# A change to a kernel

A Trainium2 kernel in raw Bass. Each change is traced through the code before it is run; then its result is given, and at the end why.

## The inputs

The reference program's inputs, by name, type and shape:

~~~text
x: float32 [16, 256, 320]
ctx_2048: float32 [16, 256, 512]
fside_S_0: float32 [256]
L0_xattn_Wq: float32 [320, 320]
L0_xattn_Wk: float32 [512, 320]
L0_xattn_Wv: float32 [512, 320]
L0_xattn_Wk_ip: float32 [512, 320]
L0_xattn_Wv_ip: float32 [512, 320]
L0_xattn_Wout: float32 [320, 320]
L0_xattn_bout: float32 [320]
L1_xattn_W_q: float32 [320, 320]
L1_xattn_W_k: float32 [512, 320]
L1_xattn_W_v: float32 [512, 320]
L1_xattn_W_k_ip: float32 [512, 320]
L1_xattn_W_v_ip: float32 [512, 320]
L1_xattn_W_out: float32 [320, 320]
L1_xattn_b_out: float32 [320]
~~~

## The kernel

This version passes the check below. Parts that the changes do not touch are left out, as marked.

~~~python
from contextlib import ExitStack
import concourse.bass as bass
from concourse import mybir
F32 = mybir.dt.float32
F32R = mybir.dt.float32r
I32 = mybir.dt.int32
ALU = mybir.AluOpType
ACT = mybir.ActivationFunctionType
AX = mybir.AxisListType
B, S, C, CD, H, D = 16, 256, 320, 512, 20, 16
T = 256
HG = 4
NGRP = H // HG
SLOT = 32
CK, CC = 112, (0, 112, 208)
TWICE = 3 * CK - C
CO, TWICE_O = (0, 112, 209), 3 * CK - C - 1
MT = [(0, 112), (112, 112), (224, 96)]
OF_GROUP = ((0,), (0, 1), (1,), (1, 2), (2,))
KC = CD // 128
Q_PARTS = (0, 1, 0)
K_PARTS = (0, 0, 1)
KQ, KM = 65, 65
STACKS = 2 * len(Q_PARTS)
LEAD, ROWS = 11, 2
SCALE = float(D) ** -0.5
EPS = 1e-12
ROOT_STEPS, ROOT_SEED = 12, float(0x5f3759df)
NP = 8
S1, G1 = B * H, B * NGRP
T0, T1 = -2 * H, 2 * S1 + 4 * H
NT0, NI0, NV0, TRK0 = 77, T - 77, D + 1, KM + 4
NT, NI, NV, TRK1 = T - 4, 4, D + 6, KM + 2
N2 = NT - 128
NIP = B * NI
NS, NZ = 4, 6
AT0 = dict(q=(-9, -5, -1), k=(-8, -4, 0), spill=(-7, -3, 1), x_in=-22, xts=-14, c_in=-15, cts=-1, tl=2, norm=3, g0=3, tpt=4,
           sem=6, v=(10, 14, 18), xb_in=53, pv_out=HG + 2, sum_in=46, rec=48, rs_out=50, rows_in=(52, 54, 56), mul=(54, 56, 58), hi=(55, 57, 59), lo=(56, 58, 60), om=(64, 67), y=(65, 68), yt=(72, 73), out=69, out_t=74)
AT1 = dict(q=(0, 4, 9), k=(1, 5, 10), spill=(2, 6, 11), x_in=-22, xts=-9, c_in=-15, ctn=-4, cts=-2, v=(6, 8), gr=(12, 13), gl=(13, 14),
           kbd=9, scm=17, vip_in=38, vip=46, cmb=48, rs=((48, 49, 50, 51, 52, 53), (48, 49, 50, 51, 52, 53)), inv=56, f0=60, f2=61, sub=64, tx=65, sum=68, f1=71,
           ptt=72, hst=(74, 76), htl=(75, 77), om=(78, 82), y=(79, 83), out=84, xb_in=66)
NORM, ONCE = -9, -6
ROOTS = tuple(range(2 * H, 2 * H + 32, 4))
FILL0, WV0, WO0 = 4 - H, (-7 - H, -3 - H), -8
WQ_IN, WQ_HI, WQ_LO = S1 - 39, S1 - 35, S1 - 34
WK_IN, WK_HI, WK_LO = S1 - 38, S1 - 33, S1 - 32
WV_IN, WV_HI, WV_LO = S1 - 28, S1 - 24, S1 - 23
WO_IN, WO_HI, WO_LO = S1 + 28, S1 + 32, S1 + 33
MASKS_IN, SMALL, PADS, SEL_IN = S1 - 21, S1 - 19, S1 - 30, S1 - 16
ONES_OF = (S1 - 18, S1 + 2)
def of0(t, off):
    b, r = divmod(t - off, H)
    return b + 1 if r == 0 and 0 <= b + 1 < B else None
def of1(t, off):
    return of0(t - S1, off)
def both(t, off0, off1):
    return [b for b in (of0(t, off0), None if of1(t, off1) is None else B + of1(t, off1)) if b is not None]
def due_group(t, off, lo=0, hi=2 * G1):
    g, r = divmod(t - off, HG)
    return g if r == 0 and lo <= g < hi else None
def stacked(b):
    return 16 * STACKS * b + (16 if b > B else 0)
def mrows(g):
    return 16 * (g // 2 + 1)
class Ring:
    def __init__(self, banks):
        self.banks, self.freed, self.until, self.bank = banks, [None] * len(banks), [T0] * len(banks), {}
    def take(self, key, freed, until, among):
        n = min(range(among), key=lambda i: self.until[i])
        free, self.freed[n], self.until[n] = self.freed[n], freed, until
        self.bank[key] = self.banks[n]
        return self.bank[key], free
def product(e, out, pairs):
    for n, (lhs, rhs) in enumerate(pairs):
        ins = e.matmul(out, lhs, rhs, start=(n == 0), stop=(n == len(pairs) - 1))
    return ins
def product3(e, out, lhs, rhs, cut_l, cut_r, chunks):
    return product(e, out, [(cut_l(lhs[i], c), cut_r(rhs[j], c)) for c in range(chunks) for i, j in ((0, 0), (1, 0), (0, 1))])
def semaphores(nc, ctx, names):
    return {n: ctx.enter_context(nc.semaphore("s_" + n)) for n in names.split()}
def whole(w_dr):
    return w_dr.rearrange("(k p) n -> p k n", p=128)
def build(nc, ctx, a, parts_h, sel_h, rows_h, vall, pv_h, sums_h, x1, x1_t, out):
    def tiles(stack):
        def sb(name, shape, dt=F32):
            return stack.enter_context(nc.sbuf_tensor(name, shape, dt))
        def pair(name, shape):
            return sb(name + "H", shape, F32R), sb(name + "L", shape, F32R)
        return sb, pair
    with ExitStack() as raw:
        sb, _ = tiles(raw)
        WQR, WKR, WVR, WOR = ([sb(f"{n}R{i}", [128, k, C]) for i in range(2)] for n, k in (("WQ", 3), ("WK", KC), ("WV", KC), ("WO", 3)))
    sb, pair = tiles(ctx)
    WQ, WK, WV, WO = pair("WQ", [128, 3, C]), pair("WK", [128, KC, C]), pair("WV", [128, KC, C]), pair("WO", [128, 3, C])
    IDENT, MASK, HALF = sb("IDENT", [128, 128]), sb("MASK", [128, 2]), sb("HALF", [128, 8])
    XT, XTS = sb("XT", [128, 3, S]), pair("XTS", [128, 3, S])
    CT, CTS = sb("CT", [128, KC, T]), pair("CTS", [128, KC, T])
    QKF, PARTS = sb("QKF", [128, 3, 2 * S]), sb("PARTS", [128, 3, 2, 2 * S], F32R)
    QS, KS = sb("QS", [TRK0, H, S], F32R), sb("KS", [TRK0, H, T], F32R)
    MX, MN, NH = sb("MX", [128, 2, 2, 2 * HG]), sb("MN", [128, 2, 2, 4 * HG], F32R), sb("NH", [128, 2, 8 * HG])
    P, PVS = sb("P", [128, NP, 2 * S]), sb("PVS", [128, 2 * S])
    HS, HT, XB = sb("HS", [128, 2, C + 1]), pair("HT", [128, 3, S]), sb("XB", [128, 2, C])
    VB = sb("VB", [128, 2, 2, H, SLOT])
    KIP, RN = sb("KIP", [128, 3, NIP]), sb("RN", [128, 2, NIP])
    ZS = [sb(f"ZS{k}", [128, S]) for k in range(3)]
    with ExitStack() as first:
        sb, pair = tiles(first)
        with ExitStack() as raw:
            WVIR = [raw.enter_context(nc.sbuf_tensor(f"WVIR{i}", [128, KC, C], F32)) for i in range(2)]
        WVI = pair("WVI", [128, KC, C])
        VA, TA, ST = sb("VA", [NT0, 2, H, SLOT]), sb("TA", [128, 2, 2 * S]), sb("ST", [128, 2, 2 * S])
        SN, TMP = sb("SN", [128, 2, 2, NI0]), sb("TMP", [128, 2, 2, NI0])
        G0, TP, TPT, TPM = sb("G0", [NT0, T]), sb("TP", [128, 2, NT0]), sb("TPT", [NT0, S]), sb("TPM", [128, 4, 2])
        sb("in_on1", [128, 1392])
        SUMS, MASKR = sb("SUMS", [80, 2, 128]), sb("MASKR", [80, 128])
        OT, RB = sb("OT", [CK, 2, 2 * S]), sb("RB", [CK, 2, 2 * S])
        YT, IPONE = sb("YT", [128, 3, S]), sb("IPONE", [128, H])
    with ExitStack() as second:
        sb, pair = tiles(second)
        PH, KMASK, KBD = sb("PH", [128, NS, 2 * S], F32R), sb("KMASK", [128, 8, 4]), sb("KBD", [128, 3, 8, 4])
        VMASK, E21 = sb("VMASK", [80, C]), sb("E21", [128, SLOT])
        sb("in_wvi", [128, 32])
        SC, RZ = sb("SC", [128, 3, 2, 80]), sb("RZ", [128, 2, H])
        sb("in_va", [128, 118])
        VIP = sb("VIP", [80, 2, C + 1])
        PM, ZP = sb("PM", [128, 2, 2 * S]), sb("ZP", [128, 2, 2 * S])
        GH, GL = sb("GH", [128, 2, 3, 128], F32R), sb("GL", [128, 2, 3, 128], F32R)
# ... lines 128 to 130 left out
        PT, FM = sb("PT", [80, S]), sb("FM", [128, 3, 2, H])
    ZS += [PVS[:, S:2 * S]]
    def bank(name):
        return ctx.enter_context(nc.psum_tensor(name, [128, 512], F32))
    NAT = [bank(f"NAT{k}") for k in range(2)]
    TR = [bank(f"TR{k}") for k in range(2)]
    PV = bank("PV")
    ring = Ring([bank(f"MISC{k}") for k in range(2)] + [bank("GP")])
    GP = ring.banks[2]
    def take(key, freed, t, slots=None):
        return ring.take(key, freed, t + (slots or (1.3 if t < S1 else 0.8)), 3 if t < S1 - 2 else 2)
    flat = P[:, :, :].rearrange("p r n -> p (r n)")
    ki_raw, vi_raw = (flat[:, n:n + KC * C].rearrange("p (k n) -> p k n", n=C) for n in (0, KC * C))
    CIP, SQ = (flat[:, n:n + KC * NIP].rearrange("p (k n) -> p k n", n=NIP) for n in (2 * KC * C, 2 * KC * C + KC * NIP))
    ONES, VALL = flat[:, 3072:3200], flat[0:NIP, 3200:3200 + C]
# ... lines 146 to 151 left out
    FILLS, PV_OUTS = 8, HG * 16
    block = ctx.enter_context(nc.Block())
    def of_v(b):
        return 3 * min(b, B) + 2 * max(b - B, 0)
    def of_ht(b, i):
        return 3 * b + 3 if b < B else 3 * B + 2 * (b - B) + i + 1
    def heads_of(b):
        return ON1[:, b % 2, :, :].rearrange("p a (h s) -> p a h s", s=NV)
    def tr_free(e, s):
        if s >= 2:
            e.wait_ge(q["sum"] if s - 2 < S1 else q["exp"], s - 1)
    def root_step(e, b, n):
        z, y, w = NRM[:, 0, :, :], NRM[:, 1, :, :], NRM[:, 2, :, :]
        if n == 0:
            if b == 0:
                e.wait_ge(q["ht_lo"], 3 * B)
                e.wait_ge(q["pv"], G1)
            e.wait_ge(q["on"], NGRP * (b + 1))
            e.tensor_scalar(z, heads_of(b)[:, :, :, D + 5], 1e-30, None, ALU.max).then_inc(q["nrm"], 1)
            return
# ... lines 172 to 182 left out
    def parts_low(e, b, m):
        mn, w = MT[m][1], S + T if b < B else S + NT
        e.tensor_tensor(PARTS[0:mn, m, 1, 0:w], QKF[0:mn, m, 0:w], PARTS[0:mn, m, 0, 0:w].bitcast(F32), ALU.subtract).then_inc(q["qk_lo"], 1)
    @block.tensor
    def _(e):
        for t in range(T0, T1):
            g = due_group(t, HG + 5, G1)
            if g is not None:
                k, free = take(("on", g), (q["on"], g - G1 + 1), t, 0.5)
                e.wait_ge(*free)
                e.wait_ge(q["pvs"], g + 1)
                for i in range(2):
                    ins = e.transpose(k[:, i * 128:(i + 1) * 128], PVS[:, i * 128:(i + 1) * 128], IDENT[:, :])
                ins.then_inc(q["ont"], 1)
            b = of0(t, AT0["sem"])
# ... lines 198 to 314 left out
            for i, off in enumerate(AT1["hst"]):
                b = of1(t, off)
                if b is not None:
                    k, free = take(("hst", B + b, i), (q["ht_lo"], of_ht(B + b, i)), t, 1.4)
                    e.wait_ge(*free)
                    if i == 0:
                        e.wait_ge(q["tx"], b + 1)
                        e.wait_ge(q["pt"], b + 1)
                        e.wait_ge(q["vip"], b + 1)
                    for c, c0 in enumerate(CO):
                        e.matmul(k[0:CK, c * 128:(c + 1) * 128], HS[:, i, c0:c0 + CK], IDENT[:, :], start=True, stop=False, is_transpose=True)
                        ins = e.matmul(k[0:CK, c * 128:(c + 1) * 128], VIP[:, b % 2, c0:c0 + CK], PT[:, i * 128:(i + 1) * 128], start=False, stop=True)
                    ins.then_inc(q["hst"], 1)
            for i in range(2):
                for b in both(t, AT0["om"][i], AT1["om"][i]):
# ... lines 330 to 333 left out
                    if i == 0 and b == B:
                        e.wait_ge(q["w1_lo"], 4)
                    e.wait_ge(q["ht_lo"], of_ht(b, i))
                    product3(e, k[:, 0:C], HT, WO, lambda x, c: x[0:CK, c, i * 128:(i + 1) * 128],
                             lambda w, c: w[0:CK, c, :], 3).then_inc(q["om"], 1)
            for i, off in enumerate(AT0["yt"]):
                b = of0(t, off)
                if b is not None:
# ... lines 342 to 344 left out
                    for c, c0 in enumerate(CC):
                        ins = e.transpose(k[0:CK, c * 128:(c + 1) * 128], XB[:, i, c0:c0 + CK], IDENT[:, :])
                    ins.then_inc(q["yt"], 1)
            for m in range(3):
                for b in both(t, AT0["q"][m], AT1["q"][m]):
# ... lines 350 to 415 left out
            if b is not None:
                k, free = take(("scm", b), (q["sc"], b + 1), t)
                e.wait_ge(*free)
                e.wait_ge(q["kbd"], 2 * (b + 1))
                e.wait_ge(q["qk_f"], 3 * (B + b + 1))
                for i in range(2):
                    for m, (_, mn) in enumerate(MT):
                        w = mn // 4
                        ins = e.matmul(k[:, i * 80 + m * 28:i * 80 + m * 28 + w], QKF[0:mn, m, i * 128:(i + 1) * 128],
                                       KBD[0:mn, m, 0:w // 4, :], start=True, stop=True)
                ins.then_inc(q["scm"], 1)
            if t == NORM:
                k, free = take("rnm", (q["rn"], 1), t)
# ... lines 429 to 437 left out
                    ins = product(e, k[0:mn, m * NIP:(m + 1) * NIP], [(ki_raw[:, c, m0:m0 + mn], CIP[:, c, :]) for c in range(KC)])
                ins.then_inc(q["once"], 1)
                k, free = take("vall", (q["once_s"], 3), t)
                e.wait_ge(*free)
                product(e, k[0:NIP, 0:C], [(CIP[:, c, :], vi_raw[:, c, :]) for c in range(KC)]).then_inc(q["once"], 1)
    @block.scalar
    def _(e):
        e.wait_ge(q["w_q"], 48)
        e.wait_ge(q["clear"], 1)
        e.copy(WQ[0][0:CK, :, :], WQR[1][0:CK, :, :]).then_inc(q["w_hi"], 1)
        e.wait_ge(q["x_in"], 48)
        for c in range(3):
            e.copy(XTS[0][0:CK, c, :], XT[0:CK, c, :]).then_inc(q["xt_hi"], 1)
        for t in range(T0, T1):
            g = due_group(t, HG + 5, G1)
            if g is not None:
                b, hg = divmod(g - G1, NGRP)
                if b == 1 and hg == 0:
                    e.wait_ge(q["ht_lo"], 3 * B)
                    e.wait_ge(q["rs_out"], 16 * B)
                if b >= 2 and hg == 0:
                    e.wait_ge(q["tx"], b - 1)
                e.wait_ge(q["ont"], g - G1 + 1)
                e.copy(heads_of(b)[:, :, HG * hg:HG * hg + HG, :],
                       ring.bank["on", g][:, 0:256].rearrange("p (v h s) -> p v h s", v=2, s=SLOT)[:, :, :, 0:NV]).then_inc(q["on"], 1)
            for c, off in enumerate(AT0["hi"]):
                b = of0(t, off)
                if b is not None:
                    n, w = 3 * b + c, CK - c // 2
                    if c == 0:
                        if b:
                            e.wait_ge(q["om"], 2 * b)
                        else:
                            e.wait_ge(q["fill"], FILLS)
                    e.wait_ge(q["num"], 2 * n + 2)
                    e.copy(HT[0][0:w, c, :], OT[0:w, n % 2, 0:S]).then_inc(q["ht_hi"], 1)
            b = of0(t, AT0["sem"])
            if b is not None:
                if b >= 2:
                    e.wait_ge(q["mx"], H * (b - 1))
                    e.wait_ge(q["sum"], H * (b - 1))
                e.wait_ge(q["snm"], b + 1)
                e.copy(SN[:, b % 2, :, :], ring.bank["sn", b][:, 0:2 * NI0].rearrange("p (a t) -> p a t", a=2)).then_inc(q["sn"], 1)
                e.wait_ge(q["stm"], b + 1)
                e.copy(ST[:, b % 2, :], ring.bank["st", b][:, :]).then_inc(q["st"], 1)
            s = t
            if 0 <= s < 2 * S1:
# ... lines 485 to 488 left out
                if s >= NP and s % HG == 0:
                    e.wait_ge(q["pv"], (s - NP) // HG + 1)
                if s < S1:
                    e.wait_ge(q["sum"], s + 1)
                    e.activation(P[:, s % NP, :], TA[:, s % 2, :], ACT.Exp, scale=SCALE).then_inc(q["exp"], 1)
                else:
# ... lines 495 to 500 left out
            for off, lo, hi, width in ((HG + 1, 0, G1, 2 * S), (HG + 3, G1, 2 * G1, S)):
                g = due_group(t, off, lo, hi)
                if g is not None:
                    if 0 < g <= G1:
                        e.wait_ge(q["pv_out"], PV_OUTS * g)
                    elif g:
                        e.wait_ge(q["ont"], g - G1)
                    e.wait_ge(q["pv"], g + 1)
                    e.copy(PVS[:, 0:width], PV[:, 0:width]).then_inc(q["pvs"], 1)
            for m in range(3):
                for b in both(t, AT0["k"][m], AT1["k"][m]):
                    mn, k, w = MT[m][1], ring.bank["qk", b, m], S + T if b < B else S + NT
                    if b and m == 0:
# ... lines 514 to 516 left out
                        else:
                            e.wait_ge(q["scm"], b - B)
                    if b:
                        e.wait_ge(q[f"spilled{m}"], 32 * b)
# ... lines 521 to 530 left out
            if b is not None:
                if b == 0:
                    e.wait_ge(q["store_t"], 48 * B)
                else:
                    e.wait_ge(q["hst"], 2 * b)
                e.wait_ge(q["ptt"], b + 1)
                e.copy(PT[:, :], ring.bank["ptt", b][0:80, 0:S]).then_inc(q["pt"], 1)
            for i in range(2):
                b = of1(t, AT1["hst"][i])
                if b is not None:
                    e.wait_ge(q["om"], 2 * (B + b - 1) + i + 1)
                    e.wait_ge(q["hst"], 2 * b + i + 1)
                    e.copy(HT[0][0:CK, :, i * 128:(i + 1) * 128],
                           ring.bank["hst", B + b, i][0:CK, 0:384].rearrange("p (c q) -> p c q", c=3)).then_inc(q["ht_hi"], 1)
            for i, off in enumerate(AT0["yt"]):
                b = of0(t, off)
                if b is not None:
                    if b and i == 0:
                        e.wait_ge(q["store_t"], 48 * b)
                    e.wait_ge(q["yt"], 2 * b + i + 1)
                    e.copy(YT[0:CK, :, i * 128:(i + 1) * 128],
                           ring.bank["yt", b, i][0:CK, 0:384].rearrange("p (c q) -> p c q", c=3)).then_inc(q["yts"], 1)
            b = of1(t, AT1["scm"])
            if b is not None:
                if b == 0:
                    e.wait_ge(q["pv"], G1 - NGRP)
                if b >= 3:
                    e.wait_ge(q["fu"], 8 * (b - 3) + 2)
                e.wait_ge(q["scm"], b + 1)
                e.mul(SC[:, b % 3, :, :], ring.bank["scm", b][:, 0:160].rearrange("p (a n) -> p a n", a=2), SCALE).then_inc(q["sc"], 1)
            for c in range(3):
                for b in both(t, AT0["xts"] + c, AT1["xts"] + c):
# ... lines 563 to 591 left out
            if b is not None:
                e.wait_ge(*((q["stm"], b) if b else (q["g0z"], 1)))
                e.wait_ge(q["g0"], b + 1)
                e.mul(G0[:, NT0:T], ring.bank["g0", b][0:NT0, 0:NI0], 0.5).then_inc(q["g0s"], 1)
            b = of0(t, AT0["tpt"])
            if b is not None:
                e.wait_ge(q["tpt"], b + 1)
                e.copy(TPT[:, :], ring.bank["tpt", b][0:NT0, 0:S]).then_inc(q["tpts"], 1)
            for n, off in enumerate(AT0["v"]):
                b = of0(t, off)
                if b is not None:
# ... lines 603 to 606 left out
                    if b >= 2 and n == 0:
                        e.wait_ge(q["pv"], NGRP * (b - 1))
                    e.wait_ge(q["vm"], 3 * b + n + 1)
                    src = ring.bank["v", b, n][0:w_n, 0:C].rearrange("p (h d) -> p h d", d=D)
                    if n == 1:
                        e.mul(dst, src, IPONE[:, 0:1]).then_inc(q["v"], 1)
                    else:
                        e.copy(dst, src).then_inc(q["v"], 1)
# ... lines 615 to 625 left out
            for n, off in enumerate(AT1["gr"]):
                b = of1(t, off)
                if b is not None:
# ... lines 629 to 637 left out
                    if n == 0:
                        e.copy(GH[:, p, 0, :], k[:, 0:128]).then_inc(q["gh"], 1)
                        e.mul(GH[:, p, 1, 0:N2], k[:, 128:NT], 2.0).then_inc(q["gh"], 1)
                    else:
                        e.copy(GH[0:N2, p, 2, 0:N2], k[0:N2, 0:N2]).then_inc(q["gh"], 1)
# ... lines 643 to 673 left out
    def _(e):
        e.memset(WQR[1][0:TWICE, 2, :], 0.0).then_inc(q["clear"], 1)
        e.memset(WOR[1][0:TWICE_O, 2, :], 0.0).then_inc(q["clear"], 1)
        e.wait_ge(q["w_hi"], 1)
        e.tensor_tensor(WQ[1][0:CK, :, :], WQR[1][0:CK, :, :], WQ[0][0:CK, :, :].bitcast(F32), ALU.subtract).then_inc(q["w_lo"], 1)
# ... lines 679 to 683 left out
        for t in range(T0, T1):
# ... lines 685 to 701 left out
            for c, off in enumerate(AT0["lo"]):
                b = of0(t, off)
                if b is not None:
                    n, w = 3 * b + c, CK - c // 2
                    if b and c == 0:
                        e.wait_ge(q["om"], 2 * b)
                    e.wait_ge(q["ht_hi"], n + 1)
                    e.tensor_tensor(HT[1][0:w, c, :], OT[0:w, n % 2, 0:S], HT[0][0:w, c, :].bitcast(F32), ALU.subtract).then_inc(q["ht_lo"], 1)
            for i in range(2):
                b = of1(t, AT1["htl"][i])
                if b is not None:
                    b += B
                    e.wait_ge(q["om"], 2 * (b - 1) + i + 1)
                    e.wait_ge(q["ht_hi"], of_ht(b, i))
                    e.tensor_tensor(HT[1][0:CK, :, i * 128:(i + 1) * 128],
                                    ring.bank["hst", b, i][0:CK, 0:384].rearrange("p (c q) -> p c q", c=3),
                                    HT[0][0:CK, :, i * 128:(i + 1) * 128].bitcast(F32), ALU.subtract).then_inc(q["ht_lo"], 1)
            for i in range(2):
                for b in both(t, AT0["y"][i], AT1["y"][i]):
                    if i == 0:
                        e.wait_ge(q["xn_in"], 16 * (b + 1))
                    e.wait_ge(q["om"], 2 * b + i + 1)
                    e.tensor_tensor(XB[:, i, :], ring.bank["om", b, i][:, 0:C], XB[:, i, :], ALU.add).then_inc(q["y"], 1)
            s = t + LEAD
            if 0 <= s < 2 * S1:
# ... lines 727 to 770 left out
            if b is not None:
                if b == 0:
                    e.wait_ge(q["pv"], G1)
                else:
                    e.wait_ge(q["tx"], b)
                e.wait_ge(q["on"], NGRP * (b + 1))
                e.reciprocal(RZ[:, :, :], heads_of(b)[:, :, :, D]).then_inc(q["cmb"], 1)
            F = [FU[:, k, :, :].rearrange("p a (h n) -> p a h n", n=4) for k in range(5)]
            b = of1(t, AT1["inv"])
            if b is not None:
                e.wait_ge(q["nrm"], ROOT_STEPS * (b + 1))
                e.wait_ge(q["cmb"], 2 * b + 1)
                e.scalar_tensor_tensor(NRM[:, 3, :, :], RZ[:, :, :], 1.0 / EPS, NRM[:, 1, :, :], ALU.mult, ALU.min).then_inc(q["cmb"], 1)
            b = of1(t, AT1["f0"])
            if b is not None:
                e.wait_ge(q["cmb"], 2 * b + 2)
                if b:
                    e.wait_ge(q["ptt"], b)
                e.tensor_tensor(F[0], heads_of(b)[:, :, :, D + 1:D + 5], NRM[:, 3, :, :].unsqueeze(3).broadcast_to([128, 2, H, 4]),
                                ALU.mult).then_inc(q["fu"], 1)
            b = of1(t, AT1["f2"])
            if b is not None:
                if b == 0:
                    e.wait_ge(q["store_t"], 48 * B)
                e.wait_ge(q["sc"], b + 1)
                e.wait_ge(q["fu"], 8 * b + 1)
                e.tensor_tensor(FU[:, 2, :, :], FU[:, 0, :, :], SC[:, b % 3, :, :], ALU.add).then_inc(q["fu"], 1)
                e.wait_ge(q["fu"], 8 * b + 2)
                e.tensor_reduce(FM[:, 0, :, :], F[2], AX.X, ALU.max).then_inc(q["fu"], 1)
            b = of1(t, AT1["sub"])
            if b is not None:
                if b:
                    e.wait_ge(q["fexp"], b)
                e.wait_ge(q["fu"], 8 * b + 3)
                e.tensor_tensor(F[3], F[2], FM[:, 0, :, :].unsqueeze(3).broadcast_to([128, 2, H, 4]), ALU.subtract).then_inc(q["fu"], 1)
            b = of1(t, AT1["sum"])
            if b is not None:
                e.wait_ge(q["fexp"], b + 1)
                e.tensor_reduce(FM[:, 1, :, :], F[4], AX.X, ALU.add).then_inc(q["fu"], 1)
                e.wait_ge(q["fu"], 8 * b + 5)
                e.reciprocal(FM[:, 2, :, :], FM[:, 1, :, :]).then_inc(q["fu"], 1)
            b = of1(t, AT1["f1"])
# ... lines 813 to 818 left out
            if b is not None:
                if b:
                    e.wait_ge(q["hst"], 2 * b)
                e.tensor_tensor(HS[:, :, 0:C].rearrange("p a (h d) -> p a h d", d=D), heads_of(b)[:, :, :, 0:D],
                                RZ[:, :, :].unsqueeze(3).broadcast_to([128, 2, H, D]), ALU.mult).then_inc(q["tx"], 1)
            b = of1(t, AT1["kbd"])
            if b is not None:
# ... lines 826 to 829 left out
                if b:
                    e.wait_ge(q["scm"], b)
                own = KIP[:, :, NI * b:NI * b + NI]
                e.tensor_tensor(KBD[0:112, 0:2, :, :], KMASK[0:112, :, :].unsqueeze(1).broadcast_to([112, 2, 8, 4]),
                                own[0:112, 0:2, :].unsqueeze(2).broadcast_to([112, 2, 8, 4]), ALU.mult).then_inc(q["kbd"], 1)
                e.tensor_tensor(KBD[0:96, 2, :, :], KMASK[0:96, :, :], own[0:96, 2, :].unsqueeze(1).broadcast_to([96, 8, 4]),
                                ALU.mult).then_inc(q["kbd"], 1)
            b = of1(t, AT1["ctn"])
            if b is not None:
# ... lines 839 to 844 left out
            if 0 <= s < S1:
# ... lines 846 to 850 left out
                e.wait_ge(q["tr"], s + 1)
                e.tensor_tensor(TA[:, s % 2, :], TR[s % 2][:, :], ST[:, b % 2, :], ALU.add).then_inc(q["sum"], 1)
            s = t - 2 - S1
            if 0 <= s < S1:
# ... lines 855 to 871 left out
            if b is not None:
                if b == 0:
                    e.wait_ge(q["w_rest"], 4 * 16)
                e.wait_ge(q["sum_in"], 16 * (b + 1))
                if b:
                    e.wait_ge(q["rs_out"], 16 * b)
                e.reciprocal(SUMS[:, 1, :], SUMS[:, 0, :]).then_inc(q["rec"], 1)
                e.wait_ge(q["rec"], 2 * b + 1)
                e.tensor_tensor(SUMS[:, 1, :], SUMS[:, 1, :], MASKR[:, :], ALU.mult).then_inc(q["rec"], 1)
            b = of0(t, AT0["tl"])
            if b is not None:
# ... lines 883 to 896 left out
            if t == FILL0:
                e.wait_ge(q["fill0"], 2)
                e.memset(VA[:, :, :, D:D + 1], 1.0).then_inc(q["fill"], 1)
                e.wait_ge(q["w_rest"], 4 * 16)
                e.tensor_copy(VB[:, :, 0, :, D], IPONE[:, :].unsqueeze(1).broadcast_to([128, 2, H])).then_inc(q["fill"], 1)
                e.memset(VB[:, :, 1, :, D:D + 1], 1.0).then_inc(q["fill"], 1)
                e.memset(HS[:, :, C:C + 1], 1.0).then_inc(q["fill"], 1)
# ... lines 904 to 924 left out
            for p, slot in enumerate(ONES_OF):
                if t == slot:
                    e.wait_ge(q["pv"], G1 - NGRP + NGRP * p)
                    e.memset(VB[:, p, 0, :, D:D + 1], 1.0).then_inc(q["vfix"], 1)
                    e.memset(VB[96:128, p, 1, :, 0:D + 1], 0.0).then_inc(q["vfix"], 1)
# ... lines 930 to 938 left out
    def _(e):
# ... lines 940 to 942 left out
        for t in range(T0, T1):
            s = t - 2 - S1
            if 0 <= s < S1:
                if s == 0:
                    e.wait_ge(q["stm"], B)
                if s == NZ - 1:
                    e.wait_ge(q["pv_out"], PV_OUTS * G1)
                if s >= NZ:
                    e.wait_ge(q["pv"], G1 + (s - NZ) // HG + 1)
                e.wait_ge(q["zp"], s + 1)
                e.tensor_tensor(ZS[s % NZ][:, :], ZP[:, s % 2, 0:S], ZP[:, s % 2, S:2 * S], ALU.add).then_inc(q["zs"], 1)
# ... lines 954 to 959 left out
            for c, off in enumerate(AT0["mul"]):
                b = of0(t, off)
                if b is not None:
                    n, w = 3 * b + c, CK - c // 2
                    o = OT[0:w, n % 2, :]
                    e.wait_ge(q[f"rows_in{n % 2}"], 32 * (n // 2 + 1))
                    e.tensor_tensor(o, o, RB[0:w, n % 2, :], ALU.mult).then_inc(q["num"], 1)
                    e.wait_ge(q["num"], 2 * n + 1)
                    e.tensor_tensor(o[:, 0:S], o[:, 0:S], o[:, S:2 * S], ALU.add).then_inc(q["num"], 1)
# ... lines 969 to 984 left out
            if b is not None:
                e.wait_ge(q["vip_in"], 16 * (b + 1))
                e.tensor_tensor(VIP[:, b % 2, 0:C], VIP[:, b % 2, 0:C], VMASK[:, :], ALU.mult).then_inc(q["vip"], 1)
            if t == NORM:
                e.wait_ge(q["w_cip"], 16)
# ... lines 990 to 998 left out
            if t == WO_IN:
                e.wait_ge(q["om"], 2 * B)
                e.memset(WOR[1][0:TWICE_O, 2, :], 0.0).then_inc(q["clear1"], 1)
            if t == WQ_LO:
                e.wait_ge(q["w1_hi"], 1)
# ... lines 1004 to 1023 left out
            if t == S1 + 3:
                e.wait_ge(q["pv"], G1)
                e.memset(VIP[:, :, C:C + 1], 0.0).then_inc(q["ready"], 1)
    @block.sync
    def _(e):
        def load_x(b):
            for c, c0 in enumerate(CC):
                src = a["x_t"][b, c0:c0 + CK, :] if b < B else x1_t[b - B, c0:c0 + CK, :]
                e.dma_start(XT[0:CK, c, :], src).then_inc(q["x_in"], 16)
        def load_ctx(b):
            e.dma_start(CT[:, :, :], a["ctx_t"][b % B].rearrange("(k q) t -> q k t", q=128)).then_inc(q["c_in"], 16)
        def load_rows(dst, w, sem):
            for c, c0 in enumerate(CC):
                e.dma_start(dst[TWICE * (c // 2):CK, c, :], w[c0 + TWICE * (c // 2):c0 + CK, :]).then_inc(sem, 16)
        def load_out(dst, w, bias, sem):
            for c, c0 in enumerate(CC):
                e.dma_start(dst[TWICE_O * (c // 2):CK - c // 2, c, :], w[c0 + TWICE * (c // 2):c0 + CK, :]).then_inc(sem, 16)
            e.dma_start(dst[CK - 1:CK, 2, :], bias).then_inc(sem, 16)
        def spill(b, m):
            m0, mn = MT[m]
            e.wait_ge(q["qk_lo"], 3 * b + m + 1)
            for i in range(2):
                e.dma_start(parts_h[b % 2, i, :, m0:m0 + mn, :].rearrange("j r t -> r j t"),
                            PARTS[0:mn, m, :, i * S:(i + 1) * S].bitcast(F32)).then_inc(q[f"spilled{m}"], 16)
        def stack(b, hg):
            h0, h1 = HG * hg, HG * hg + HG
            for r in range(len(Q_PARTS)):
                for i, dst, parts in ((0, QS, Q_PARTS), (1, KS, K_PARTS)):
                    e.dma_start(dst[16 * r:16 * r + 16, h0:h1, :].bitcast(F32),
                                parts_h[b % 2, i, parts[r], D * h0:D * h1, :].rearrange("(h d) t -> d h t", d=D)).then_inc(q[f"stack{hg}"], 16)
        load_rows(WQR[1], a["L0_xattn_Wq"], q["w_q"])
        load_x(0)
# ... lines 1056 to 1072 left out
        e.wait_ge(q["sel_h"], 32)
        e.dma_start(KS[KM:TRK0, :, :].bitcast(F32), sel_h[0:4, :].unsqueeze(1).broadcast_to([4, H, T])).then_inc(q["sel"], 16)
        e.wait_ge(q["clear"], 3)
        e.wait_ge(q["clear_q"], 1)
        for t in range(T0, T1):
# ... lines 1078 to 1084 left out
            if g is not None:
                hg, n = g % NGRP, 2 if g < G1 else 1
                e.wait_ge(q[f"mxw{g % 2}"], mrows(g))
                e.dma_start(QS[KM:KM + 2 * n, HG * hg:HG * hg + HG, :].bitcast(F32),
                            rows_h[g % 2].rearrange("(part grp c) q -> part grp (c q)", part=2, grp=2)[:, 0:n, :]
                            .rearrange("part grp q -> (part grp) q") if n == 2 else
                            rows_h[g % 2].rearrange("(part grp c) q -> part grp (c q)", part=2, grp=2)[:, 0, :]).then_inc(q[f"mrow{g % 2}"], 16)
            g = due_group(t, -4 * HG)
            if g is not None:
                b, hg = divmod(g, NGRP)
                for m in OF_GROUP[hg]:
                    e.wait_ge(q[f"spilled{m}"], 32 * (b + 1))
                if b:
                    e.wait_ge(q["tr"], HG * (g - NGRP) + HG)
                stack(b, hg)
                if b == B:
                    e.dma_start(KS[KM:TRK1, HG * hg:HG * hg + HG, :].bitcast(F32),
                                sel_h[4:6, :].unsqueeze(1).broadcast_to([2, HG, T])).then_inc(q[f"stack{hg}"], 16)
            g = due_group(t, AT0["pv_out"], 0, G1)
            if g is not None:
                b, hg = divmod(g, NGRP)
                if b >= 2 and hg == 0:
                    e.wait_ge(q["ht_lo"], 3 * (b - 1))
                e.wait_ge(q["pvs"], g + 1)
                for j in range(HG):
                    e.dma_start(pv_h[b % 2, HG * hg + j], PVS[SLOT * j:SLOT * j + D + 1, :]).then_inc(q["pv_out"], 16)
            b = of0(t, AT0["sum_in"])
            if b is not None:
                e.wait_ge(q["pv_out"], PV_OUTS * NGRP * (b + 1))
                if b:
                    e.wait_ge(q["rec"], 2 * b)
                e.dma_start(SUMS[:, 0, :], pv_h[b % 2, :, D, :].rearrange("h (k n) -> h k n", k=4)).then_inc(q["sum_in"], 16)
            b = of0(t, AT0["rs_out"])
            if b is not None:
                e.wait_ge(q["rec"], 2 * b + 2)
                e.dma_start(sums_h[b % 2], SUMS[:, 1, :]).then_inc(q["rs_out"], 16)
            for c, off in enumerate(AT0["rows_in"]):
                b = of0(t, off)
                if b is not None:
                    n, h0, h1, p0 = 3 * b + c, (0, 7, 14)[c], (7, 14, H)[c], (0, 0, TWICE_O)[c]
                    rows = D * (h1 - h0)
                    if n >= 2:
                        e.wait_ge(q["ht_lo"], n - 1)
                    if c == 0:
                        e.wait_ge(q["rs_out"], 16 * (b + 1))
                    e.dma_start(OT[p0:p0 + rows, n % 2, :], pv_h[b % 2, h0:h1, 0:D, :]).then_inc(q[f"rows_in{n % 2}"], 16)
                    e.dma_start(RB[p0:p0 + rows, n % 2, :], sums_h[b % 2, 4 * h0:4 * h1, :].rearrange("(h k) n -> h (k n)", k=4).unsqueeze(1)
                                .broadcast_to([h1 - h0, D, 2 * S])).then_inc(q[f"rows_in{n % 2}"], 16)
            for m in range(3):
                for b in both(t, AT0["spill"][m], AT1["spill"][m]):
                    if b >= 2:
                        for hg in (g for g in range(NGRP) if m in OF_GROUP[g]):
                            e.wait_ge(q[f"stack{hg}"], stacked(b - 1))
                    spill(b, m)
            if t == ONCE:
                e.wait_ge(q["once_s"], 3)
                e.dma_start(vall, VALL).then_inc(q["vall_out"], 16)
            b = of1(t, AT1["vip_in"])
            if b is not None:
                if b < 2:
                    e.wait_ge(q["ready"], 4)
                if b:
                    e.wait_ge(q["vip"], b)
                if b >= 2:
                    e.wait_ge(q["hst"], 2 * (b - 1))
                e.dma_start(VIP[:, b % 2, 0:C], vall[NI * b:NI * b + NI, :].unsqueeze(0).broadcast_to([H, NI, C])).then_inc(q["vip_in"], 16)
            b = of0(t, AT0["xb_in"])
            if b is not None:
                if b:
                    e.wait_ge(q["store"], 16 * b)
                    e.wait_ge(q["yt"], 2 * b)
                e.dma_start(XB[:, :, :], a["x"][b].rearrange("(a q) c -> q a c", q=128)).then_inc(q["xn_in"], 16)
            b = of1(t, AT1["xb_in"])
            if b is not None:
                e.wait_ge(q["store"], 16 * (B + b))
                if b == 0:
                    e.wait_ge(q["yt"], 2 * B)
                e.dma_start(XB[:, :, :], x1[b].rearrange("(a q) c -> q a c", q=128)).then_inc(q["xn_in"], 16)
            b = of0(t, AT0["out"])
            if b is not None:
                e.wait_ge(q["y"], 2 * b + 2)
                e.dma_start(x1[b].rearrange("(a q) c -> q a c", q=128), XB[:, :, :]).then_inc(q["store"], 16)
            b = of1(t, AT1["out"])
            if b is not None:
                e.wait_ge(q["y"], 2 * (B + b) + 2)
                e.dma_start(out[b].rearrange("(a q) c -> q a c", q=128), XB[:, :, :]).then_inc(q["store"], 16)
            b = of0(t, AT0["out_t"])
            if b is not None:
                e.wait_ge(q["yts"], 2 * b + 2)
                for c, c0 in enumerate(CC):
                    e.dma_start(x1_t[b, c0 + TWICE * (c // 2):c0 + CK, :], YT[TWICE * (c // 2):CK, c, :]).then_inc(q["store_t"], 16)
            b = of0(t, AT0["x_in"])
            if b is not None and b > 1:
                e.wait_ge(q["xt_lo"], 3 * b)
                load_x(b)
            b = of1(t, AT1["x_in"])
            if b is not None:
                e.wait_ge(q["xt_lo"], 3 * (B + b))
                e.wait_ge(q["store_t"], 48 * min(b + 12, B))
                load_x(B + b)
            b = of0(t, AT0["c_in"])
            if b:
                e.wait_ge(q["ct_lo"], b)
                e.wait_ge(q["g0"], b)
                load_ctx(b)
            b = of1(t, AT1["c_in"])
            if b is not None:
                e.wait_ge(q["ct_lo"], B + b)
                if b == 0:
                    e.wait_ge(q["g0"], B)
                load_ctx(B + b)
            if t == WQ_IN:
                e.wait_ge(q["qk"], 3 * B)
                load_rows(WQR[1], a["L1_xattn_W_q"], q["w1_q"])
            if t == WK_IN:
                e.dma_start(WKR[1][:, :, :], whole(a["L1_xattn_W_k"])).then_inc(q["w1_k"], 16)
            if t == WV_IN:
                e.wait_ge(q["vm"], 3 * B - 2)
                e.dma_start(WVR[1][:, :, :], whole(a["L1_xattn_W_v"])).then_inc(q["w1_v"], 16)
            if t == MASKS_IN:
                e.wait_ge(q["vm"], 3 * B)
                e.dma_start(KMASK[:, :, :], a["kmask"]).then_inc(q["w1_m"], 16)
                e.dma_start(VMASK[:, :], a["vmask"]).then_inc(q["w1_m"], 16)
            if t == WO_IN:
                e.wait_ge(q["om"], 2 * B)
                load_out(WOR[1], a["L1_xattn_W_out"], a["bias1"], q["w1_o"])
        e.wait_ge(q["store"], 32 * B)
        e.wait_ge(q["store_t"], 48 * B)
        for hg in range(NGRP):
            e.wait_ge(q[f"stack{hg}"], stacked(2 * B))
def program(nc, a, out):
    x1 = nc.dram_tensor("x1", (B, S, C), F32, kind="Internal").ap()
    x1_t = nc.dram_tensor("x1_t", (B, C, S), F32, kind="Internal").ap()
    parts = nc.dram_tensor("qk_parts", (2, 2, 2, C, S), F32, kind="Internal").ap()
    sel = nc.dram_tensor("row_sel", (6, T), F32, kind="Internal").ap()
    rows = nc.dram_tensor("max_rows", (2, 32, 128), F32, kind="Internal").ap()
    vall = nc.dram_tensor("v_ip", (B * 4, C), F32, kind="Internal").ap()
    pv = nc.dram_tensor("head_rows", (2, H, D + 1, 2 * S), F32, kind="Internal").ap()
    sums = nc.dram_tensor("head_sums", (2, 4 * H, 128), F32, kind="Internal").ap()
    with ExitStack() as ctx:
        build(nc, ctx, a, parts, sel, rows, vall, pv, sums, x1, x1_t, out)
def kernel(**inputs):
    import numpy as np
    import concourse.bacc as _bacc
    from concourse.bass_utils import run_bass_kernel_spmd as _run
    arr = {k: np.ascontiguousarray(v) for k, v in inputs.items()}
    ctx2048 = arr.pop("ctx_2048")
    arr["x_t"] = np.ascontiguousarray(arr["x"].transpose(0, 2, 1))
    arr["ctx_t"] = np.ascontiguousarray(ctx2048.transpose(0, 2, 1))
    arr["ctx_ip_t"] = np.ascontiguousarray(ctx2048[:, -4:, :].transpose(2, 0, 1).reshape(CD, B * 4))
    arr["bias0"] = np.ascontiguousarray(arr.pop("L0_xattn_bout").reshape(1, C))
    arr["bias1"] = np.ascontiguousarray(arr.pop("L1_xattn_b_out").reshape(1, C))
    arr["ident"] = np.eye(128, dtype=np.float32)
    for n, nt in ((0, 77), (1, T - 4)):
        s = np.zeros((2, 2 - n, T), np.float32)
        s[:, 0, :nt] = 1
# ... lines 1241 to 1244 left out
    arr["mask_rows"] = np.ascontiguousarray(np.tile(np.concatenate([np.ones((2, 128), np.float32), arr["fside_S_0"].reshape(2, 128)]), (H, 1)))
# ... lines 1246 to 1251 left out
    for name, v in arr.items():
        arrays[f"in_{name}"] = v
        args[name] = nc.dram_tensor(f"in_{name}", v.shape, mybir.dt.from_np(v.dtype), kind="ExternalInput").ap()
    out = nc.dram_tensor("out_0", (B, S, C), F32, kind="ExternalOutput").ap()
# ... lines 1256 to 1259 left out
~~~

## The check

Each version is built for the chip and then run in the instruction-level simulator with its race detector on. The run must end, and the outputs must be finite and agree with the reference within bounds. A version can fail by a data race, a semaphore race, a deadlock, NaN or inf, wrong values, a read of memory that it has not written, or a refusal by the build. The simulator fills memory that was never written with NaN and refuses most reads of bytes that still belong to an earlier tile.

## Change 1, to the kernel above

~~~diff
--- before.py
+++ after.py
@@ -35,7 +35,9 @@
 NIP = B * NI
 NS, NZ = 4, 6
 AT0 = dict(q=(-9, -5, -1), k=(-8, -4, 0), spill=(-7, -3, 1), x_in=-22, xts=-14, c_in=-15, cts=-1, tl=2, norm=3, g0=3, tpt=4,
-           sem=6, v=(10, 14, 18), xb_in=53, pv_out=HG + 2, sum_in=46, rec=48, rs_out=50, rows_in=(52, 54, 56), mul=(54, 56, 58), hi=(55, 57, 59), lo=(56, 58, 60), om=(64, 67), y=(65, 68), yt=(72, 73), out=69, out_t=74)
+           sem=6, v=(10, 14, 18), xb_in=61,
+           sum_in=46, rec=50, rs_out=52, rows_in=(56, 58, 60), mul=(60, 62, 64), hi=(62, 64, 66), lo=(63, 65, 67),
+           om=(70, 73), y=(71, 74), yt=(78, 79), out=75, out_t=80)
 AT1 = dict(q=(0, 4, 9), k=(1, 5, 10), spill=(2, 6, 11), x_in=-22, xts=-9, c_in=-15, ctn=-4, cts=-2, v=(6, 8), gr=(12, 13), gl=(13, 14),
            kbd=9, scm=17, vip_in=38, vip=46, cmb=48, rs=((48, 49, 50, 51, 52, 53), (48, 49, 50, 51, 52, 53)), inv=56, f0=60, f2=61, sub=64, tx=65, sum=68, f1=71,
            ptt=72, hst=(74, 76), htl=(75, 77), om=(78, 82), y=(79, 83), out=84, xb_in=66)
@@ -45,7 +47,7 @@
 WQ_IN, WQ_HI, WQ_LO = S1 - 39, S1 - 35, S1 - 34
 WK_IN, WK_HI, WK_LO = S1 - 38, S1 - 33, S1 - 32
 WV_IN, WV_HI, WV_LO = S1 - 28, S1 - 24, S1 - 23
-WO_IN, WO_HI, WO_LO = S1 + 28, S1 + 32, S1 + 33
+WO_IN, WO_HI, WO_LO = S1 + 36, S1 + 41, S1 + 42
 MASKS_IN, SMALL, PADS, SEL_IN = S1 - 21, S1 - 19, S1 - 30, S1 - 16
 ONES_OF = (S1 - 18, S1 + 2)
 def of0(t, off):
@@ -460,6 +462,26 @@
                 e.wait_ge(q["ont"], g - G1 + 1)
                 e.copy(heads_of(b)[:, :, HG * hg:HG * hg + HG, :],
                        ring.bank["on", g][:, 0:256].rearrange("p (v h s) -> p v h s", v=2, s=SLOT)[:, :, :, 0:NV]).then_inc(q["on"], 1)
+            g = due_group(t, HG + 2, 0, G1)
+            if g is not None:
+                b, hg = divmod(g, NGRP)
+                if b >= 2 and hg == 0:
+                    e.wait_ge(q["ht_lo"], 3 * (b - 1))
+                e.wait_ge(q["pvs"], g + 1)
+                for j in range(HG):
+                    e.dma_start(pv_h[b % 2, HG * hg + j], PVS[SLOT * j:SLOT * j + D + 1, :]).then_inc(q["pv_out"], 16)
+            for c, off in enumerate(AT0["rows_in"]):
+                b = of0(t, off)
+                if b is not None:
+                    n, h0, h1, p0 = 3 * b + c, (0, 7, 14)[c], (7, 14, H)[c], (0, 0, TWICE_O)[c]
+                    rows = D * (h1 - h0)
+                    if n >= 2:
+                        e.wait_ge(q["ht_lo"], n - 1)
+                    if c == 0:
+                        e.wait_ge(q["rs_out"], 16 * (b + 1))
+                    e.dma_start(OT[p0:p0 + rows, n % 2, :], pv_h[b % 2, h0:h1, 0:D, :]).then_inc(q[f"rows_in{n % 2}"], 16)
+                    e.dma_start(RB[p0:p0 + rows, n % 2, :], sums_h[b % 2, 4 * h0:4 * h1, :].rearrange("(h k) n -> h (k n)", k=4).unsqueeze(1)
+                                .broadcast_to([h1 - h0, D, 2 * S])).then_inc(q[f"rows_in{n % 2}"], 16)
             for c, off in enumerate(AT0["hi"]):
                 b = of0(t, off)
                 if b is not None:
@@ -1100,14 +1122,6 @@
                 if b == B:
                     e.dma_start(KS[KM:TRK1, HG * hg:HG * hg + HG, :].bitcast(F32),
                                 sel_h[4:6, :].unsqueeze(1).broadcast_to([2, HG, T])).then_inc(q[f"stack{hg}"], 16)
-            g = due_group(t, AT0["pv_out"], 0, G1)
-            if g is not None:
-                b, hg = divmod(g, NGRP)
-                if b >= 2 and hg == 0:
-                    e.wait_ge(q["ht_lo"], 3 * (b - 1))
-                e.wait_ge(q["pvs"], g + 1)
-                for j in range(HG):
-                    e.dma_start(pv_h[b % 2, HG * hg + j], PVS[SLOT * j:SLOT * j + D + 1, :]).then_inc(q["pv_out"], 16)
             b = of0(t, AT0["sum_in"])
             if b is not None:
                 e.wait_ge(q["pv_out"], PV_OUTS * NGRP * (b + 1))
@@ -1118,18 +1132,6 @@
             if b is not None:
                 e.wait_ge(q["rec"], 2 * b + 2)
                 e.dma_start(sums_h[b % 2], SUMS[:, 1, :]).then_inc(q["rs_out"], 16)
-            for c, off in enumerate(AT0["rows_in"]):
-                b = of0(t, off)
-                if b is not None:
-                    n, h0, h1, p0 = 3 * b + c, (0, 7, 14)[c], (7, 14, H)[c], (0, 0, TWICE_O)[c]
-                    rows = D * (h1 - h0)
-                    if n >= 2:
-                        e.wait_ge(q["ht_lo"], n - 1)
-                    if c == 0:
-                        e.wait_ge(q["rs_out"], 16 * (b + 1))
-                    e.dma_start(OT[p0:p0 + rows, n % 2, :], pv_h[b % 2, h0:h1, 0:D, :]).then_inc(q[f"rows_in{n % 2}"], 16)
-                    e.dma_start(RB[p0:p0 + rows, n % 2, :], sums_h[b % 2, 4 * h0:4 * h1, :].rearrange("(h k) n -> h (k n)", k=4).unsqueeze(1)
-                                .broadcast_to([h1 - h0, D, 2 * S])).then_inc(q[f"rows_in{n % 2}"], 16)
             for m in range(3):
                 for b in both(t, AT0["spill"][m], AT1["spill"][m]):
                     if b >= 2:
@@ -1180,7 +1182,7 @@
             b = of1(t, AT1["x_in"])
             if b is not None:
                 e.wait_ge(q["xt_lo"], 3 * (B + b))
-                e.wait_ge(q["store_t"], 48 * min(b + 12, B))
+                e.wait_ge(q["store_t"], 48 * min(b + 11, B))
                 load_x(B + b)
             b = of0(t, AT0["c_in"])
             if b:
~~~

### Trace

1. Hunks in order.
- `AT0`: layer-0 tail offsets move. `xb_in` 53→61, `rec` 48→50, `rs_out` 50→52, `rows_in` (56,58,60), `mul` (60,62,64), `hi` (62,64,66), `lo` (63,65,67), `om` (70,73), `y` (71,74), `yt` (78,79), `out` 75, `out_t` 80. Key `pv_out` goes. Buffers: OT, RB, HT, XB, YT, SUMS.
- `WO_IN, WO_HI, WO_LO` become S1+36, S1+41, S1+42.
- Scalar gains the `pv_out` block (PVS to `pv_h`) and the `rows_in` block (`pv_h`/`sums_h` to OT/RB), both before `hi`.
- Sync loses both blocks, with their waits on `ht_lo`, `pvs` and `rs_out`.
- Layer-1 `x_in` waits for `store_t` 48*min(b+11, B).

2. Time base. `of0` returns `b + 1` from `divmod(t - off, H)`, so batch b runs at t = off + 20(b-1). S1 = 320 and G1 = 80. `due_group` gives t = 4g + off.

3. `xb_in`: batch b is at 20b+41. It waits for `store` 16b (out of b-1 at 20b+35) and `yt` 2b (20b+39 on tensor). The `y` addition is at 20b+51 and waits for `xn_in`. Every producer comes earlier, so this closes.

4. `store_t`: out_t of batch k is at 20k+60, and layer-1 x_in of b at 278+20b. For b=0, 11 batches are asked; k=10 is issued at 260 and k=11 at 280, so exactly 528 is outstanding. For b=4, 15 are asked: k=14 at 340 against x_in at 358. For b=5, 16 are asked: k=15 at 360 against 378. The read of `x1_t[b]` needs only b+1 batches. Closed by `48 * min(b + 11, B)`.

5. Weights: the last layer-0 `om` is at 73+280 = 353. `WO_IN` = 356 waits for `om` 2B. `WO_LO` = 362 precedes the first layer-1 om at 320-20+78 = 378. No cycle appears here.

6. PVS on scalar: the copy for g is at 4g+5 and waits for `pv_out` 64g. The DMAs of g-1 are issued on the same queue at 4g+2, so the wait can be met. The DMA waits for `q["pvs"], g + 1` before reading PVS. That matters because issue order does not give completion; the wait covers it. DMA from the ACT queue is legal, as the Trainium skill's DMA page lists ACT as an HWDGE issuer, and SBUF and DRAM are its only operands.

7. Sums: for batch 0 the last pv_out group is g=4 at t=22, sum_in t=26, rec t=30, rs_out t=32. Scalar's `rows_in` c=0 at t=36 waits for `rs_out` 16. None of these waits on a later scalar instruction. n=0 (t=36) and n=1 (t=38) carry no `ht_lo` wait and are issued.

8. Does `rows_in` n=2 wait on something scalar itself has yet to do? For b=0, c=2, offset 60 gives t=40. `if n >= 2: e.wait_ge(q["ht_lo"], n - 1)` asks for `ht_lo` >= 1. The first increment is vector's `lo` c=0, offset 63, t=43, which first runs `e.wait_ge(q["ht_hi"], n + 1)`, that is `ht_hi` >= 1. The first `ht_hi` increment is scalar's `e.copy(HT[0][0:w, c, :], OT[0:w, n % 2, 0:S])` with offset 62, t=42. Scalar is one in-order instruction stream and is held at t=40, so that copy is never reached. The other printed `ht_hi` increment is the layer-1 one, later still on scalar; the other printed `ht_lo` increments, on vector, are layer-1 too. The cycle is scalar t=40 → vector t=43 → scalar t=42.

9. Was this wait harmless on sync? There sync could stand at it while scalar ran `hi` c=0 at 55-20 = 35 and vector `lo` at 36. The move, together with the new offsets, puts the wait and its producer on one queue with the wait first.

10. A second cycle of the same kind lies in the pv block. For g=10 (b=2, hg=0), t=46 waits for `ht_lo` 3. That needs batch 0's c=2 `hi`, offset 66, also t=46, and it stands below the pv block in scalar's loop body. Even without step 8, scalar would stop here.

11. Could anything fail before t=40? The new DMAs keep their waits: `rows_in0` and `rows_in1` receive 32 per n, `mul` waits for 32*(n//2+1), and n=2 is never issued. `pv_h[0]` is not rewritten before g=10. Slices and shapes are copied unchanged from the removed blocks. Nothing printed shows an earlier race or a build objection.

12. Weighing: the cycle in step 8 is met on every schedule, since each link is a semaphore wait and program order on scalar. The cycle in step 10 is as certain but later. Forecast: scalar stops at its t=40 wait for `ht_lo`, vector at its wait for `ht_hi`, and the rest piles up behind them, so the run should not end.

Verdict before the run: it deadlocks (chance of passing: 2 in 100).

### Result

The version deadlocked.

~~~text
DeadlockException: Deadlock detected!
simulate(): machine quiescent with 49 timeline(s) still parked — deadlock:
  core 0 I-15032: parked on SemWait { wait: SyncWait { sync_type: semaphore, id: 170, ant_name: Some("s_ht_lo"), wait_mode: sem_ge_imm, wait_value: Some(1), wait_reg: None }, receive_overhead_ns: 4 }
  core 0 I-20631: parked on SemWait { wait: SyncWait { sync_type: semaphore, id: 156, ant_name: Some("s_exp"), wait_mode: sem_ge_imm, wait_value: Some(41), wait_reg: None }, receive_overhead_ns: 11 }
  core 0 I-28953: parked on SemWait { wait: SyncWait { sync_type: semaphore, id: 134, ant_name: Some("s_qk_hi"), wait_mode: sem_ge_imm, wait_value: Some(12), wait_reg: None }, receive_overhead_ns: 35 }
  core 0 I-30924: parked on SemWait { wait: SyncWait { sync_type: semaphore, id: 135, ant_name: Some("s_qk_lo"), wait_mode: sem_ge_imm, wait_value: Some(12), wait_reg: None }, receive_overhead_ns: 0 }
[cut]
~~~

## Trying a fix

Step 8 found it: `s_ht_lo` with value 1 is scalar's `rows_in` wait for n=2, standing before the `hi` copy it needs. Step 10 names the second cycle, in the `pv_out` block. The message is cut. Scalar must issue after `lo` c=0, and guard `pv_h` by its reads.

~~~diff
--- before.py
+++ after.py
@@ -37,5 +37,5 @@
 AT0 = dict(q=(-9, -5, -1), k=(-8, -4, 0), spill=(-7, -3, 1), x_in=-22, xts=-14, c_in=-15, cts=-1, tl=2, norm=3, g0=3, tpt=4,
            sem=6, v=(10, 14, 18), xb_in=61,
-           sum_in=46, rec=50, rs_out=52, rows_in=(56, 58, 60), mul=(60, 62, 64), hi=(62, 64, 66), lo=(63, 65, 67),
+           sum_in=46, rec=50, rs_out=52, rows_in=(56, 58, 64), mul=(60, 62, 65), hi=(62, 64, 66), lo=(63, 65, 67),
            om=(70, 73), y=(71, 74), yt=(78, 79), out=75, out_t=80)
 AT1 = dict(q=(0, 4, 9), k=(1, 5, 10), spill=(2, 6, 11), x_in=-22, xts=-9, c_in=-15, ctn=-4, cts=-2, v=(6, 8), gr=(12, 13), gl=(13, 14),
@@ -467,5 +467,6 @@
                 b, hg = divmod(g, NGRP)
                 if b >= 2 and hg == 0:
-                    e.wait_ge(q["ht_lo"], 3 * (b - 1))
+                    for n in (3 * b - 5, 3 * b - 4):
+                        e.wait_ge(q[f"rows_in{n % 2}"], 32 * (n // 2 + 1))
                 e.wait_ge(q["pvs"], g + 1)
                 for j in range(HG):
~~~

For batch 0, `hi` c=0 is at 42, `lo` at 43 and the third `rows_in` at 44. At 46 the `pv_out` block waits for `rows_in1` 32 and `rows_in0` 64, both already issued, so `pv_h` is overwritten only after its reads. Later increments follow that wait on scalar. The offsets of `hi` and `lo` stay, so layer-1 guards keep their distances. A left-out wait of vector or gpsimd could still close a cycle; passing is likelier. Chance of passing: 77 in 100.

The patched version passed the check.

The run confirms that no wait is left unmet and that no race is found; the patched version was not run on a chip. The patch cures the fault and keeps both DMA blocks on scalar. It gives up some lead: the third `rows_in` stands four steps later, one before its `mul`. Neither the `mul` shift to 65 nor the new `pv_h` guard was tested alone, so the need for each is not proven by a run. By the printed code the old `ht_lo` guard could not stay where the `pv_out` block stands with these `hi` offsets, since it is what closes the cycle of step 10.

## Why change 1 failed

The deciding rule, read from the code and the message, is that one engine's stream cannot pass its own unmet wait, so a wait must not stand ahead of a link in its own producer chain. In the first kernel the same waits stood on sync, so scalar stayed free to run the `hi` copies they depend on. A chip would hang too, by the same cycle (not run).

The trace in hindsight. The forecast of a deadlock was right, and steps 8 and 9 decided it. Step 12's "vector at its wait for `ht_hi`" is not confirmed: the printed part of the message shows waits on `s_exp`, `s_qk_hi` and `s_qk_lo` but none on `ht_hi`, it is cut, and vector may have stopped before t=43. The second cycle of step 10 recounts correctly, but the failing run stopped before it, and the patched version does not have it. The closures of steps 3 to 6 on `xb_in`, `store_t`, the weights and PVS are borne out by the patched version's pass, which keeps those offsets and waits.

To carry over. When a block with its waits moves to another engine's stream, follow each wait back to the increment that brings the semaphore to the waited value, and check that no link needs a later instruction of the receiving engine, including order within one loop body.
